# A change to a kernel

A Trainium2 kernel in raw Bass. Each change is traced through the code before it is run; then its result is given, and at the end why.

## The inputs

From the reference program:

~~~python
kernel_name = 'mk_perceiver_d1_seqx_r4_973fd2'
~~~

The reference program's inputs, by name, type and shape:

~~~text
x: float32 [16, 64, 512]
ctx_1024: float32 [16, 1601, 256]
L0_xattn_Wq: float32 [512, 512]
L0_xattn_bq: float32 [512]
L0_xattn_Wk: float32 [256, 512]
L0_xattn_bk: float32 [512]
L0_xattn_Wv: float32 [256, 512]
L0_xattn_bv: float32 [512]
L0_xattn_Wkv_dca: float32 [256, 1024]
L0_xattn_bkv_dca: float32 [1024]
L0_xattn_qn_w: float32 [32]
L0_xattn_qn_b: float32 [32]
L0_xattn_kn_w: float32 [32]
L0_xattn_kn_b: float32 [32]
L0_xattn_kn_dca_w: float32 [32]
L0_xattn_kn_dca_b: float32 [32]
L0_xattn_Wo: float32 [512, 512]
L0_xattn_bo: float32 [512]
L0_attn_Wq: float32 [512, 512]
L0_attn_Wk: float32 [512, 128]
L0_attn_Wv: float32 [512, 128]
L0_attn_Wo: float32 [512, 512]
L0_ffn_w_gate_router: float32 [8, 512]
L0_ffn_w_gate_proj: float32 [8, 192, 512]
L0_ffn_w_up_proj: float32 [8, 192, 512]
L0_ffn_w_down_proj: float32 [8, 512, 192]
~~~

## The kernel

This version passes the check below. Parts that the changes do not touch are left out, as marked.

~~~python
from contextlib import ExitStack
import concourse.bass as bass
from concourse import mybir
ALU = mybir.AluOpType
ACT = mybir.ActivationFunctionType
AX_X = mybir.AxisListType.X
F32 = mybir.dt.float32
F32R = mybir.dt.float32r
U32 = mybir.dt.uint32
I32 = mybir.dt.int32
P = 128
B, SQ, D = 16, 64, 512
SK, DC, DCA = 1601, 256, 16
H, HD = 16, 32
T = B * SQ
# ... lines 16 to 27 left out
TAIL_ROWS, DCA_ROWS = (0, 64), (DCA_ROW, 0)
# ... lines 29 to 32 left out
E_, F = 8, 192
# ... lines 34 to 37 left out
TILES = 2 * T // P + E_ - 1
SLOT_ROWS = (E_ + 1) * REGION
TOK, TOK_S, GAIN, WEIGHT, FIRST, HIGH, RSTD, SHIFT, ROW = range(D, D + 9)
PICK = 2
CONSTS = P + 2 * NT + 2 * E_ + 2 * TILES + 1
SPARE = 3 * T
# ... lines 44 to 60 left out
def transposes(pe, bank, src, ident, n=KD):
# ... lines 62 to 69 left out
def split_product(pe, bank, terms, exact=()):
# ... lines 71 to 80 left out
def rsqrt_refine(nc, dve, out, tmp, v, eps, seed, first, second, count):
    nc.vector.scalar_tensor_tensor(out=tmp, in0=v, scalar=eps, in1=seed, op0=ALU.add, op1=ALU.mult).then_inc(first, 1)
    dve.wait_ge(first, count)
    nc.vector.scalar_tensor_tensor(out=tmp, in0=tmp, scalar=-0.5, in1=seed, op0=ALU.mult, op1=ALU.mult).then_inc(second, 1)
    dve.wait_ge(second, count)
    return nc.vector.scalar_tensor_tensor(out=out, in0=tmp, scalar=1.5, in1=seed, op0=ALU.add, op1=ALU.mult)
# ... lines 87 to 90 left out
def load_context(sp, io, g, b, free=None):
# ... lines 92 to 98 left out
def prepare(nc, io, g, psum):
    with ExitStack() as ctx:
# ... lines 101 to 145 left out
        with nc.Block() as block:
# ... lines 147 to 234 left out
            def _(pool):
                pool.sem_inc(s["qsq"], 2)
                def square(i, u):
                    pool.wait_ge(s["qb"], done(i, u))
                    pool.wait_ge(s["qrd"], before(i, u))
                    nc.gpsimd.tensor_tensor(sq[:, u], qc[:, u], qc[:, u], ALU.mult).then_inc(s["qsq"], 1)
# ... lines 241 to 267 left out
            def _(dve):
# ... lines 269 to 288 left out
                def normalise_x(i, u):
                    t = i * 2 + u
                    dve.wait_ge(s["trx"], before(i, u))
                    nc.vector.tensor_scalar(xn[:, u], g.x[:, t, 0:D], mv[:, t, 0:1], rs[:].unsqueeze(2)[:, t, :],
                                            ALU.subtract, ALU.mult).then_inc(s["xn"], 1)
                def center(w):
                    rows, n = w.shape[0], w.shape[1] // HD
                    sums = msum[:].rearrange("p k h -> p (k h)")[0:rows, 0:n]
                    link(nc.vector.tensor_reduce(sums, head_view(w), AX_X, ALU.add))
                    link(nc.vector.scalar_tensor_tensor(out=head_view(w), in0=spread(sums, HD), scalar=-1.0 / HD,
                                                        in1=head_view(w), op0=ALU.mult, op1=ALU.add))
# ... lines 300 to 302 left out
                def score_range():
                    dve.wait_ge(s["norms"], 16)
                    for n in range(2):
                        last = nc.vector.tensor_tensor(cross[:, n], norms[:, 2:6, :], norms[:, n:n + 1, :].to_broadcast([1, 4, HD]),
                                                       ALU.mult)
                    link(last)
                    link(nc.vector.tensor_tensor(cross, cross, cross, ALU.mult))
                    nc.vector.tensor_reduce(peak[:], cross, AX_X, ALU.max)
                    link(nc.vector.tensor_reduce(power[:], cross, AX_X, ALU.add))
                    link(nc.vector.tensor_scalar(power[:, 0, 0:4:2], peak[:, 0, 0:4:2], 1.25 * HD / 15, None, ALU.mult))
# ... lines 313 to 336 left out
                def scale_heads(i, u):
# ... lines 338 to 342 left out
                    nc.vector.scalar_tensor_tensor(out=head_view(qn[:, u]), in0=head_view(qc[:, u]), scalar=HD ** 0.5,
                                                   in1=spread(qr[:, u], HD), op0=ALU.mult, op1=ALU.mult).then_inc(s["qm"], 1)
# ... lines 345 to 380 left out
            def _(pe):
# ... lines 382 to 388 left out
                def project(i, u, first=False):
                    pe.wait_ge(s["xe"], done(i, u))
                    pe.wait_ge(s["qb"], before(i, u))
                    for k in range(KD):
                        if first:
# ... lines 394 to 433 left out
def score_maxima(nc, io, g, psum):
    K_BANK, TR_BANK, S_BANK, M_BANK = 0, 1, 2, 4
    with ExitStack() as ctx:
# ... lines 437 to 466 left out
        with nc.Block() as block:
# ... lines 468 to 529 left out
            def _(dve):
                links = s["link"]
                def start(b):
                    nc.vector.memset(queries[:], 0.0).then_inc(s["clear"], 1)
                    dve.wait_ge(s["clear"], b + 1)
                    for i in range(4):
                        rows, at = slice(i * HD, (i + 1) * HD), slice(i * SQ, (i + 1) * SQ)
                        nc.vector.tensor_copy(queries[rows, :, at], g.q[rows, :, bass.ds(b * SQ, SQ)]).then_inc(s["q"], 1)
                    nc.vector.memset(best[:, 0], MASKED).then_inc(s["fresh"], 1)
                def chunk(b, c, w):
# ... lines 540 to 543 left out
                    nc.vector.tensor_tensor(sq[0:w], kc[0:w], kc[0:w], ALU.mult).then_inc(links, 1)
# ... lines 545 to 550 left out
                    nc.vector.scalar_tensor_tensor(out=head_view(kn[0:w]), in0=head_view(kc[0:w]), scalar=HD ** 0.5,
                                                   in1=spread(kr[0:w], HD), op0=ALU.mult, op1=ALU.mult).then_inc(s["km"], 1)
# ... lines 553 to 564 left out
                def finish(b):
                    dve.wait_ge(s["sc"], (b + 1) * (CH + 1))
                    reduce(best[:, 1], DCA).then_inc(s["second"], 1)
                    dve.wait_ge(s["second"], b + 1)
                    nc.vector.tensor_scalar(best[:], best[:], -1.0, None, ALU.mult).then_inc(s["neg"], 1)
# ... lines 570 to 572 left out
def cross_attention(nc, io, g, psum):
    K_BANK, V_BANK, TR_BANK, S_BANK, O_BANK = 0, 1, 2, 3, 7
    S_PLACES = (S_BANK, S_BANK + 2, V_BANK)
    with ExitStack() as ctx:
# ... lines 577 to 619 left out
        def batches(eng, name, first, steps):
            def run(guarded):
                first(guarded)
# ... lines 623 to 649 left out
        def normalise(b, wait, engine):
            for n, dst in enumerate((g.ctx, od)):
                engine.tensor_tensor(dst[:], o_sb[:, n, :, 0:HD], spread(rinv[:, n], HD), ALU.mult).then_inc(s["onp"], 1)
            wait.wait_ge(s["onp"], b * 2 + 2)
            engine.tensor_tensor(g.ctx[:], g.ctx[:], od[:], ALU.add).then_inc(s["on"], 1)
        with nc.Block() as block:
            @block.sync
            def _(sp):
                def second_values(i, half):
                    rows = slice(DCA_ROWS[half], DCA_ROWS[half] + DCA)
                    sp.wait_ge(s["pv"], unit(i, same_tail((TAIL, UNITS - 1)[half])))
                    sp.dma_start(g.v_last[rows, half, 1, :, 0:HD],
# ... lines 662 to 712 left out
            def _(act):
# ... lines 714 to 730 left out
                def k_evac(i, n):
# ... lines 732 to 734 left out
                    if tail(n):
                        for half, first in enumerate(TAIL_ROWS):
                            act.wait_ge(s["sc"], unit(i, same_tail((TAIL, UNITS - 1)[half])))
                            last = nc.scalar.activation(k32[:, 2 + half, :, first:first + LM], bank[:, :, first:first + LM],
# ... lines 739 to 743 left out
                def v_evac(i, n):
# ... lines 745 to 747 left out
                    if tail(n):
                        for half in range(2):
                            rows = slice(half * 64, half * 64 + 64)
                            act.wait_ge(s["pv"], unit(i, same_tail((TAIL, UNITS - 1)[half])))
                            last = nc.scalar.copy(g.v_last[rows, half, 0, :, 0:HD], bank[rows])
# ... lines 753 to 778 left out
                def first(guarded):
# ... lines 780 to 821 left out
                batches(act, "act", first, steps)
            @block.gpsimd
            def _(pool):
# ... lines 825 to 835 left out
                def square(i, n):
# ... lines 837 to 839 left out
                    nc.gpsimd.tensor_tensor(sq[:, buf(n)], kc[:, buf(n)], kc[:, buf(n)], ALU.mult).then_inc(s["ksq"], 1)
# ... lines 841 to 847 left out
                def first(guarded):
# ... lines 849 to 865 left out
                batches(pool, "pool", first, steps)
# ... lines 867 to 869 left out
            def _(dve):
# ... lines 871 to 882 left out
                def k_norm(i, n):
# ... lines 884 to 889 left out
                    nc.vector.scalar_tensor_tensor(out=head_view(kn[:, buf(n)]), in0=head_view(kc[:, buf(n)]),
                                                   scalar=HD ** 0.5, in1=spread(kr[:, buf(n)], HD),
                                                   op0=ALU.mult, op1=ALU.mult).then_inc(s["km"], 1)
                def queries(b, i, u, guarded):
                    dve.wait_ge(s["sc"], unit(i, u))
                    for rows, cols in blocks:
                        nc.vector.tensor_copy(g.qbd[rows, :, cols], g.q[rows, :, bass.ds(b * SQ, SQ)]).then_inc(s["qb"], 1)
# ... lines 897 to 899 left out
                def second_keys(i, half):
                    first = DCA_ROWS[half]
                    dve.wait_ge(s["sc"], unit(i, same_tail((TAIL, UNITS - 1)[half])))
                    nc.vector.tensor_copy(k32[:, 2 + half, :, first:first + DCA],
# ... lines 904 to 912 left out
                def first(guarded):
# ... lines 914 to 927 left out
                def first_norm(u):
# ... lines 929 to 932 left out
                    nc.vector.tensor_scalar(kc[:, u], g.x[:, u, 0:D], g.ln["mv"][:, u, 0:1], g.ln["rs"][:, u],
                                            ALU.subtract, ALU.mult).then_inc(s["wxn"], 1)
# ... lines 935 to 952 left out
                batches(dve, "dve", first, steps)
            @block.tensor
            def _(pe):
# ... lines 956 to 976 left out
                def scores(i, u, j, guarded, values_done=None, turned_done=None):
# ... lines 978 to 999 left out
                    for n in range(GROUPS):
                        for a in range(2):
                            rows = slice(a * 2 * HD, (a + 1) * 2 * HD)
                            last = pe.matmul(out[n][a], k32[rows, k_buf(u), n, :], g.qbd[rows, n, :],
# ... lines 1004 to 1032 left out
                def first(guarded):
# ... lines 1034 to 1080 left out
                batches(pe, "pe", first, steps)
# ... lines 1082 to 1085 left out
class Route:
    def __init__(self, nc, stack):
# ... lines 1088 to 1094 left out
        self.before = c[:, 0:P]
# ... lines 1096 to 1099 left out
        self.turns, self.firsts = c[:, at:at + TILES], c[:, at + TILES:at + 2 * TILES]
# ... lines 1101 to 1116 left out
        self.both = sb("both", [P, R, 2, E_])
# ... lines 1118 to 1127 left out
        self.tables = {name: sb(f"table_{name}", shape, dt) for name, shape, dt in (
            ("n", [P, E_], F32), ("over", [P, E_, REGION // P], F32), ("jump", [P, E_], F32), ("past", [P, TILES, E_], F32),
            ("expert", [P, TILES], F32), ("where", [P, TILES], F32), ("upper", [P, TILES], F32),
            ("lower", [P, TILES], F32), ("first", [P, TILES], I32), ("index", [P, TILES], I32))}
# ... lines 1132 to 1161 left out
    bank = psum[:, ROUTE, RANKS:RANKS + 3 * E_]
# ... lines 1163 to 1193 left out
def route_norm(nc, g, dve, i):
# ... lines 1195 to 1204 left out
    nc.vector.scalar_tensor_tensor(out=g.x[:, i * 2:i * 2 + 2, SHIFT], in0=r.mv[:, i, :, 0], scalar=-1.0, in1=rstd,
                                   op0=ALU.mult, op1=ALU.mult)
def route_sums(nc, g, dve, psum):
    r = g.route
    dve.wait_ge(r.s["columns"], 1)
    nc.vector.tensor_scalar(r.sums[:], psum[:, ROUTE, LOGITS:LOGITS + E_], -1.0, None, ALU.mult).then_inc(r.s["sums"], 1)
    r.link(dve, nc.vector.tensor_copy(r.count[:, 0], r.bases))
def route_logits(nc, g, dve, psum, i):
# ... lines 1213 to 1216 left out
    for u in range(2):
        last = nc.vector.scalar_tensor_tensor(out=r.logits[:, i, u], in0=r.sums[:], scalar=r.mv[:, i, u, 0:1],
                                              in1=psum[:, ROUTE, LOGITS + u * E_:LOGITS + (u + 1) * E_],
                                              op0=ALU.mult, op1=ALU.add)
    last.then_inc(r.s["logits"], 1)
def route_top(nc, g, dve, i):
# ... lines 1223 to 1230 left out
    nc.vector.tensor_tensor(r.gap_n[:, i], r.gap[:, i], g.x[:, i * 2:i * 2 + 2, RSTD], ALU.mult).then_inc(r.s["gap"], 1)
# ... lines 1232 to 1236 left out
    nc.vector.tensor_tensor(r.both[:, i], r.pick[:, i, 0], r.pick[:, i, 1], ALU.add).then_inc(r.s["both"], 1)
def route_rows(nc, g, dve, i):
# ... lines 1239 to 1245 left out
    r.link(dve, nc.vector.tensor_tensor(x[:, :, WEIGHT], r.ex[:, i], r.w1[:, i], ALU.mult))
    nc.vector.tensor_tensor(x[:, :, GAIN], r.w1[:, i], x[:, :, WEIGHT], ALU.subtract)
def route_place(nc, g, dve, psum, i):
    r = g.route
    dve.wait_ge(r.s["pf"], i + 1)
    bank = psum[:, ROUTE, RANKS:RANKS + 3 * E_]
# ... lines 1252 to 1254 left out
    for n in range(PICK):
        last = nc.vector.tensor_tensor(r.found[:, n], r.pick[:, i, n], r.rank[:, i], ALU.mult)
# ... lines 1257 to 1260 left out
def route_tables(nc, g, dve):
# ... lines 1262 to 1267 left out
    r.link(dve, nc.vector.tensor_scalar(t["jump"][:], t["n"][:], -float(P), float(REGION), ALU.mult, ALU.add))
    for e in range(1, E_):
        r.link(dve, nc.vector.tensor_tensor(t["n"][:, e:e + 1], t["n"][:, e:e + 1], t["n"][:, e - 1:e], ALU.add))
    r.link(dve, nc.vector.tensor_tensor(t["past"][:], t["n"][:].unsqueeze(1).to_broadcast([P, TILES, E_]),
                                        spread(r.turns, E_), ALU.is_le))
    r.link(dve, nc.vector.tensor_reduce(t["expert"][:], t["past"][:], AX_X, ALU.add))
    r.link(dve, nc.vector.tensor_tensor(t["past"][:], t["past"][:], t["jump"][:].unsqueeze(1).to_broadcast([P, TILES, E_]), ALU.mult))
    r.link(dve, nc.vector.tensor_reduce(t["where"][:], t["past"][:], AX_X, ALU.add))
    nc.vector.tensor_tensor(t["first"][:], t["where"][:], r.firsts, ALU.add)
# ... lines 1277 to 1280 left out
def self_attention(nc, io, g, psum):
    VW = HD + 1
    OP, TR, QB, KB, SB, PB = 0, 1, 2, 3, 4, 6
    r, R = g.route, ROUNDS
    with ExitStack() as ctx:
# ... lines 1286 to 1312 left out
        with nc.Block() as block:
# ... lines 1314 to 1334 left out
            def _(act):
# ... lines 1336 to 1350 left out
                def qv_evac(i, u):
# ... lines 1352 to 1357 left out
                    for b in range(2):
                        rows = slice(b * SQ, (b + 1) * SQ)
                        for r in range(2):
                            last = nc.scalar.copy(vv[rows, u, b ^ r, :, b, 0:HD], bank[rows, r])
# ... lines 1362 to 1405 left out
            def _(dve):
# ... lines 1407 to 1412 left out
                for n, dst in enumerate((g.ctx, g.od)):
                    nc.vector.tensor_tensor(dst[:], g.o_sb[:, n, :, 0:HD], spread(g.rinv[:, n], HD), ALU.mult).then_inc(s["last_np"], 1)
# ... lines 1415 to 1432 left out
                def norm(i, u):
# ... lines 1434 to 1438 left out
                    nc.vector.tensor_scalar(xn[:, u], g.x[:, i * 2 + u, 0:D], mv[:, u, 0:1], rs[:, u],
                                            ALU.subtract, ALU.mult).then_inc(s["xn"], 1)
                def keys(i, u):
# ... lines 1442 to 1444 left out
                    for n in range(KV):
                        rows = slice(n * HD, (n + 1) * HD)
                        last = nc.vector.tensor_copy(kT[rows, u, :, n, :], bank[rows])
                    last.then_inc(s["ke"], 1)
                def softmax(i, u):
                    dve.wait_ge(s["sp"], done(i, u))
                    dve.wait_ge(s["ex"], before(i, u))
                    nc.vector.scalar_tensor_tensor(
                        out=sm[:, u], in0=psum[:, SB:SB + 2, :].rearrange("p a (h t) -> p (a h) t", t=SQ), scalar=SCALE,
                        in1=mask[:].unsqueeze(1).to_broadcast([P, H, SQ]), op0=ALU.mult, op1=ALU.add).then_inc(s["sm"], 1)
# ... lines 1455 to 1459 left out
                def normalise(i, u):
# ... lines 1461 to 1468 left out
                    for a in range(2):
                        bank = psum[:, PB + a, 0:8 * VW].rearrange("p (h n) -> p h n", n=VW)
                        last = nc.vector.tensor_tensor(head_view(co[:, u])[:, 8 * a:8 * a + 8, :], bank[:, :, 0:HD],
                                                       spread(ri[:, u, 8 * a:8 * a + 8], HD), ALU.mult)
# ... lines 1473 to 1523 left out
            def _(pe):
# ... lines 1525 to 1570 left out
                def scores(i, u):
# ... lines 1572 to 1574 left out
                    for n in range(GROUPS):
                        for j in range(2):
                            rows = slice(j * SQ, (j + 1) * SQ)
                            out = psum[rows, SB + n // 2, :].rearrange("p (v b t) -> p v b t", v=KV, b=2)[:, :, n % 2, :]
                            last = pe.matmul(out, qT[:, u, n, rows], kT[:, u, j], start=True, stop=True)
# ... lines 1580 to 1591 left out
                def weighted(i, u):
# ... lines 1593 to 1598 left out
                    for p in range(PAIRS):
                        if p % 4 == 0:
                            pe.wait_ge(s[f"pe{p // 4}"], done(i, u))
                        for j in range(2):
                            rows = slice(j * SQ, (j + 1) * SQ)
                            last = pe.matmul(psum[rows, PB + p // 4, (p % 4) * 2 * VW:(p % 4 + 1) * 2 * VW], pT[:, u, p, rows],
# ... lines 1605 to 1660 left out
                        route_ranks(g, pe, psum, i - 1)
                    else:
                        route_columns(g, pe, psum)
                    out_product2(i, 0, more)
                    if more:
                        turn_x(i + 1, 0)
                    out_product2(i, 1, more)
                    if more:
                        turn_x(i + 1, 1)
                rounds(pe, steps)
def experts(nc, io, g, psum):
    TR, GU, HT, DN = 0, 2, 4, 6
    XB = 5
    with ExitStack() as ctx:
        def sb(name, shape, dt=F32):
            return ctx.enter_context(nc.sbuf_tensor(name, shape, dt))
        s = Sems(nc, ctx, "moe")
        w = ctx.enter_context(nc.sbuf_tensor("experts", [P, E_ * WBLOCK], F32R, side="right"))
        rest = ctx.enter_context(nc.sbuf_tensor("experts_rest", [P, 2, E_ // 2, D], F32R, side="right"))
        r, raws = g.route, [g.raw[:, n, :] for n in range(2)]
        rows = g.flat[:, 0:XB * ROW].rearrange("p (n d) -> p n d", n=XB)
        xn = g.flat[:, XB * ROW:XB * ROW + 2 * D].rearrange("p (n d) -> p n d", n=2)
        x_hi = sb("moe_xhi", [P, 2, KD, P], F32R)
        x_lo = sb("moe_xlo", [P, 2, KD, P], F32R)
        y = r.y
        total_1 = sb("moe_total", [P, D])
        total = [g.flat[:, XB * ROW + 2 * D:XB * ROW + 3 * D], total_1[:]]
        gate = sb("moe_g", [P, 2, F])
        hid = sb("moe_h", [P, 2, 2 * P])
        h_hi = sb("moe_hhi", [P, 2, 2, P], F32R)
        h_lo = sb("moe_hlo", [P, 2, 2, P], F32R)
        second = sb("moe_second", [P, TILES])
        weight = sb("moe_weight", [P, TILES])
        chosen = sb("moe_chosen", [P, TILES])
        at_first = sb("moe_at_first", [P, TILES], U32)
        at_second = sb("moe_at_second", [P, TILES], U32)
        t = r.tables
        def block(e, part):
            at = e * WBLOCK + part * WHALF
            return w[:, at:at + WHALF]
        ORDER = (0, 1, 1, 0, 1, 0, 1, 0)
        AFTER = (0, 0, 0, 1, 2, 4, 5, 6)
        LOADS = {5: 5, 6: 6, 8: 7}
        last = ROUNDS - 1
        def raw_turn(e):
            return 1 + sum(ORDER[n] == ORDER[e] for n in range(2, e)) + (ORDER[e] == 0)
        def table(eng, name, j, low, top):
            return eng.value_load(t[name][0:1, j:j + 1], min_val=low, max_val=top)
        with nc.Block() as blk:
            @blk.sync
            def _(sp):
                def load(e):
                    if e == 3:
                        sp.wait_ge(s["rest_lo"], 1)
                    else:
                        sp.wait_ge(s["wlo"], e if e == 2 else e - 1)
                    load_expert(sp, io, raws[ORDER[e]], e).then_inc(s[f"raw{ORDER[e]}"], 16)
                def rows_in(j):
                    first = table(sp, "first", j, 0, SLOT_ROWS - P)
                    if j >= XB:
                        sp.wait_ge(s["total"], j - XB + 1)
                    sp.dma_start(rows[:, j % XB, :], io["slots"][bass.ds(first, P), :]).then_inc(s[f"rows{j % XB}"], 16)
                sp.wait_ge(s["wlo"], 1)
                sp.dma_start(raws[0].rearrange("p (n d) -> p n d", d=D), io["wd_rest"]).then_inc(s["raw0"], 16)
                sp.wait_ge(s["tables"], 1)
                sp.wait_ge(r.s["slots"], 16 * ROUNDS * 2 * PICK)
                for j in range(XB):
                    rows_in(j)
                for e in range(2, 5):
                    load(e)
                for j in range(XB, TILES):
                    rows_in(j)
                    if j in LOADS:
                        load(LOADS[j])
                for n in range(2):
                    sp.wait_ge(s[f"first{n}"], 16 * ((TILES + 1 - n) // 2))
                    sp.wait_ge(s[f"second{n}"], 16 * ((TILES + 1 - n) // 2))
            @blk.gpsimd
            def _(pool):
                route_scatter(nc, io, g, pool, last)
# ... lines 1741 to 1755 stand in the diff
            @blk.scalar
            def _(act):
                def high(e):
                    if e >= 2:
                        act.wait_ge(s[f"raw{ORDER[e]}"], 16 * raw_turn(e))
                    nc.scalar.copy(block(e, 0), raws[ORDER[e]]).then_inc(s["whi"], 1)
                def x_norm(j):
                    act.wait_ge(s[f"rows{j % XB}"], 16 * (j // XB + 1))
                    if j >= 2:
                        act.wait_ge(s["tr"], j - 1)
                    row = rows[:, j % XB, :]
                    nc.scalar.activation(xn[:, j % 2], row[:, 0:D], ACT.Identity, bias=row[:, SHIFT:SHIFT + 1],
                                         scale=row[:, RSTD:RSTD + 1]).then_inc(s["xn"], 1)
                def x_high(j):
                    act.wait_ge(s["tr"], j + 1)
                    if j >= 2:
                        act.wait_ge(s["gu"], j - 1)
                    nc.scalar.copy(x_hi[:, j % 2], psum[:, TR + j % 2, :].rearrange("p (k t) -> p k t", k=KD)).then_inc(s["xhi"], 1)
                def silu(j):
                    act.wait_ge(s["gu"], j + 1)
                    if j >= 2:
                        act.wait_ge(s["hid"], j - 1)
                    nc.scalar.activation(gate[:, j % 2], psum[:, GU + j % 2, 0:F], ACT.Silu).then_inc(s["gate"], 1)
                def h_high(j):
                    act.wait_ge(s["th"], j + 1)
                    if j >= 2:
                        act.wait_ge(s["dn"], j - 1)
                    nc.scalar.copy(h_hi[:, j % 2], psum[:, HT + j % 2, 0:2 * P].rearrange("p (k t) -> p k t", k=2)).then_inc(s["hhi"], 1)
                def scale(j):
                    act.wait_ge(s["dn"], j + 1)
# ... lines 1786 to 1792 stand in the diff
                route_seed(nc, g, act, last)
                high(0)
                route_exp(nc, g, act, last)
                act.preload_act_table(ACT.Silu)
                high(1)
                act.wait_ge(s["raw0"], 16)
                nc.scalar.copy(rest[:, 0].rearrange("p n d -> p (n d)"), raws[0]).then_inc(s["rest_hi"], 1)
                x_norm(0)
                x_norm(1)
                x_high(0)
                x_high(1)
                for j in range(TILES + 1):
                    if 0 < j and j + 1 < TILES:
                        x_high(j + 1)
                    if j + 2 < TILES:
                        x_norm(j + 2)
                    if j < TILES:
                        silu(j)
                    if j:
                        scale(j - 1)
                    if j < TILES:
                        h_high(j)
                    for e in range(2, E_):
                        if AFTER[e] == j:
                            high(e)
            @blk.vector
            def _(dve):
                def x_low(j):
                    dve.wait_ge(s["xhi"], j + 1)
                    if j >= 2:
                        dve.wait_ge(s["gu"], j - 1)
                    nc.vector.tensor_tensor(x_lo[:, j % 2], psum[:, TR + j % 2, :].rearrange("p (k t) -> p k t", k=KD),
                                            x_hi[:, j % 2].bitcast(F32), ALU.subtract).then_inc(s["xlo"], 1)
                def weights(j):
                    dve.wait_ge(s[f"rows{j % XB}"], 16 * (j // XB + 1))
                    row = rows[:, j % XB, :]
                    expert = t["expert"][:, j:j + 1]
                    nc.vector.scalar_tensor_tensor(out=second[:, j:j + 1], in0=row[:, FIRST:FIRST + 1], scalar=expert,
                                                   in1=row[:, GAIN:GAIN + 1], op0=ALU.is_equal, op1=ALU.mult)
                    nc.vector.scalar_tensor_tensor(out=chosen[:, j:j + 1], in0=row[:, HIGH:HIGH + 1], scalar=expert,
                                                   in1=r.all_tokens, op0=ALU.is_equal, op1=ALU.mult).then_inc(s["chosen"], 1)
                    dve.wait_ge(s["chosen"], j + 1)
                    nc.vector.tensor_tensor(at_first[:, j:j + 1], row[:, TOK:TOK + 1], chosen[:, j:j + 1], ALU.add)
                    nc.vector.scalar_tensor_tensor(out=at_second[:, j:j + 1], in0=chosen[:, j:j + 1], scalar=-2.0,
                                                   in1=row[:, TOK_S:TOK_S + 1], op0=ALU.mult, op1=ALU.add)
                    nc.vector.tensor_tensor(weight[:, j:j + 1], second[:, j:j + 1], row[:, WEIGHT:WEIGHT + 1], ALU.add)\
                        .then_inc(s["weight"], 1)
                def hidden(j):
                    dve.wait_ge(s["gate"], j + 1)
                    if j >= 2:
                        dve.wait_ge(s["th"], j - 1)
                    up = psum[:, GU + j % 2, F:2 * F]
                    nc.vector.tensor_tensor(hid[:, j % 2, 0:P], gate[:, j % 2, 0:P], up[:, 0:P], ALU.mult)
                    for n, name in enumerate(("lower", "upper")):
                        last_op = nc.vector.scalar_tensor_tensor(
                            out=hid[:, j % 2, P + n * 64:P + (n + 1) * 64], in0=gate[:, j % 2, P:F],
                            scalar=t[name][:, j:j + 1], in1=up[:, P:F], op0=ALU.mult, op1=ALU.mult)
                    last_op.then_inc(s["hid"], 1)
                def h_low(j):
                    dve.wait_ge(s["hhi"], j + 1)
                    if j >= 2:
# ... lines 1854 to 1859 stand in the diff
                        .then_inc(s["wlo"], 1)
                route_stats(nc, g, last, 1)
                route_norm(nc, g, dve, last)
                route_logits(nc, g, dve, psum, last)
                route_top(nc, g, dve, last)
                route_rows(nc, g, dve, last)
                route_place(nc, g, dve, psum, last)
                route_tables(nc, g, dve)
                dve.sem_inc(s["tables"], 1)
                low(0)
                low(1)
                x_low(0)
                x_low(1)
                dve.wait_ge(s["rest_hi"], 1)
                nc.vector.tensor_tensor(rest[:, 1].rearrange("p n d -> p (n d)"), raws[0],
                                        rest[:, 0].rearrange("p n d -> p (n d)").bitcast(F32), ALU.subtract).then_inc(s["rest_lo"], 1)
                for j in range(TILES):
                    weights(j)
                    hidden(j)
# ... lines 1879 to 1887 stand in the diff
                    pe.wait_ge(s["xn"], j + 1)
                    if j >= 2:
                        pe.wait_ge(s["xlo"], j - 1)
                    transposes(pe, psum[:, TR + j % 2, :], xn[:, j % 2, :], g.ident[:]).then_inc(s["tr"], 1)
                def gate_up(j, base, need):
                    pe.wait_ge(s["xhi"], j + 1)
                    pe.wait_ge(s["xlo"], j + 1)
                    pe.wait_ge(s["wlo"], need)
                    if j >= 2:
                        pe.wait_ge(s["hid"], j - 1)
                    terms = [(x_hi[:, j % 2, k, :], x_lo[:, j % 2, k, :], w[:, bass.ds(base + k * 2 * F, 2 * F)],
                              w[:, bass.ds(base + (WHALF + k * 2 * F), 2 * F)]) for k in range(KD)]
                    split_product(pe, psum[:, GU + j % 2, 0:2 * F], terms).then_inc(s["gu"], 1)
                def turn_hidden(j):
                    pe.wait_ge(s["hid"], j + 1)
                    if j >= 2:
                        pe.wait_ge(s["hlo"], j - 1)
                    transposes(pe, psum[:, HT + j % 2, :], hid[:, j % 2, :], g.ident[:], 2).then_inc(s["th"], 1)
                def down(j, base, at):
                    pe.wait_ge(s["hhi"], j + 1)
                    pe.wait_ge(s["hlo"], j + 1)
                    if j == 0:
                        pe.wait_ge(s["rest_hi"], 1)
# ... lines 1911 to 1916 stand in the diff
                             (h_hi[:, j % 2, 1, :], h_lo[:, j % 2, 1, :], hi[:, bass.ds(at, D)], lo[:, bass.ds(at, D)])]
                    split_product(pe, psum[:, DN + j % 2, :], terms).then_inc(s["dn"], 1)
                def steer(j):
                    e = table(pe, "index", j, 0, E_ - 1)
                    return e * WBLOCK, e % (E_ // 2) * D, e + 1 if j < E_ else E_
                for u in range(2):
                    route_turn(g, pe, last, u, psum[:, TR + u, :])
                for u in range(2):
                    route_product(g, pe, psum, last, u)
                route_ranks(g, pe, psum, last)
                pe.wait_ge(s["tables"], 1)
                held = [steer(0)]
                turn(0)
                for j in range(TILES + 1):
                    if j + 1 < TILES:
                        turn(j + 1)
                        held.append(steer(j + 1))
                    if j < TILES:
                        gate_up(j, held[j][0], held[j][2])
                    if j:
                        down(j - 1, held[j - 1][0], held[j - 1][1])
                    if j < TILES:
                        turn_hidden(j)
def build(nc, io):
    with ExitStack() as ctx:
        psum = ctx.enter_context(nc.psum_tensor("psum", [P, 8, 512], F32))
        class Shared:
            pass
        g = Shared()
        g.guards = {}
        def sb(stack, name, shape, dt=F32):
            return stack.enter_context(nc.sbuf_tensor(name, shape, dt))
        g.flat = sb(ctx, "x_sb", [P, NT * ROW])
        g.x = g.flat[:].rearrange("p (t d) -> p t d", d=ROW)
        g.ident = sb(ctx, "ident_sb", [P, P])
        g.cols = sb(ctx, "cols_sb", [P, 12])
        moe = ctx.enter_context(ExitStack())
        with ExitStack() as out_ctx:
            g.bo = sb(out_ctx, "bo_sb", [P, D])
            g.ctxT = sb(out_ctx, "ctxT", [P, 2, 2, T + SQ])
            g.wo = sb(out_ctx, "xa_wo", [P, KD, D])
            g.sa_wq = sb(out_ctx, "sa_wq", [P, KD, D])
            g.sa_wk = sb(out_ctx, "sa_wk", [P, KD, P])
            g.sa_wv = sb(out_ctx, "sa_wv", [P, KD, P])
            g.mask = sb(out_ctx, "mask", [P, SQ])
            g.sa_wo = sb(out_ctx, "sa_wo", [P, KD, D])
            g.kc = sb(out_ctx, "kc", [P, 3, D])
            g.o_sb = sb(out_ctx, "o_sb", [P, 2, PAIRS, VW1])
            g.rinv = sb(out_ctx, "rinv", [P, 2, PAIRS])
            g.od = sb(out_ctx, "od", [P, PAIRS, HD])
            g.ctx = sb(out_ctx, "ctx_sb", [P, PAIRS, HD])
            g.ln = {name: sb(out_ctx, f"sa_{name}", [P, 2, n]) for name, n in (("st", 6), ("mv", 2), ("rs", 1), ("rlog", 1), ("rseed", 1), ("rtmp", 1))}
            g.landed = [out_ctx.enter_context(nc.semaphore(f"context_{n}")) for n in range(len(LANDING) + 1)]
            with ExitStack() as xa:
                g.guard = sb(xa, "guard", [1, 1], I32)
                g.bk = sb(xa, "bk_sb", [P, D])
                g.wk_hi = sb(xa, "wk_hi", [P, KC, D], F32R)
                g.wk_lo = sb(xa, "wk_lo", [P, KC, D], F32R)
                g.wv_hi = sb(xa, "wv_hi", [P, KC, D], F32R)
                g.wv_lo = sb(xa, "wv_lo", [P, KC, D], F32R)
                g.q = sb(xa, "q_sb", [P, GROUPS, T])
                g.kd = sb(xa, "kd_sb", [P, GROUPS, B * DCA])
                g.y = sb(xa, "y_sb", [P, KC, LAST * P])
                g.y_tail = sb(xa, "y_tail", [P, KC, P])
                g.qbd = sb(xa, "qbd", [P, GROUPS, 2 * SQ])
                g.y_hi = sb(xa, "y_hi", [P, 3, KC, P], F32R)
                g.y_lo = sb(xa, "y_lo", [P, 3, KC, P], F32R)
                g.k32 = sb(xa, "k32", [P, 4, GROUPS, P])
                g.v = sb(xa, "v_sb", [P, VBUFS, H, VW1])
                g.v_last = sb(xa, "v_last", [P, 2, 2, H, VW1])
                prepare(nc, io, g, psum)
                score_maxima(nc, io, g, psum)
                cross_attention(nc, io, g, psum)
            g.route = Route(nc, moe)
            g.raw = moe.enter_context(nc.sbuf_tensor("expert_raw", [P, 2, WHALF], F32, side="right"))
            self_attention(nc, io, g, psum)
        experts(nc, io, g, psum)
def kernel(**inputs):
    import numpy as np
    import concourse.bacc as bacc
    from concourse.bass_utils import run_bass_kernel_spmd
    a = {k: np.asarray(v) for k, v in inputs.items()}
    f32 = np.float32
    G2 = PAIRS // 4
    kv_w = np.concatenate([a["L0_xattn_Wk"], a["L0_xattn_Wv"]], 1).reshape(DC, H, 2, HD)
    kv_b = np.concatenate([a["L0_xattn_bk"], a["L0_xattn_bv"]]).reshape(H, 2, HD)
    dca_w = a["L0_xattn_Wkv_dca"].reshape(DC, 2, D)
    dca_b = a["L0_xattn_bkv_dca"].reshape(2, D)
    def by_pair(v):
        return v.reshape((G2, 4, 2, HD) + v.shape[1:]).swapaxes(1, 2).reshape((KD, P) + v.shape[1:])
    rows = np.arange(P)
    tail_rows = [((rows >= first) & (rows < first + LM)).astype(f32) for first in TAIL_ROWS]
    dca_rows = [((rows >= first) & (rows < first + DCA)).astype(f32) for first in DCA_ROWS]
    cols = np.stack([np.tile(a[f"L0_xattn_{n}"], 4) for n in ("qn_w", "qn_b", "kn_w", "kn_b", "kn_dca_w", "kn_dca_b")]
                    + [tail_rows[0], dca_rows[0], np.full(P, HD * HEAD_EPS, f32), np.full(P, LN_EPS, f32),
                       tail_rows[1], dca_rows[1]], 1)
    context = a["ctx_1024"]
    tails = np.zeros((B // 2, DC, P), f32)
    for half, first in enumerate(TAIL_ROWS):
        tails[:, :, first:first + LM] = context[half::2, LAST * P:SM].transpose(0, 2, 1)
    wd = a["L0_ffn_w_down_proj"].transpose(0, 2, 1)
    gate_up = np.concatenate([a["L0_ffn_w_gate_proj"], a["L0_ffn_w_up_proj"]], 1).transpose(0, 2, 1)
    gate_up = gate_up.reshape(E_, KD, P, 2 * F).swapaxes(1, 2).reshape(E_, P, GATE_UP)
    tokens = np.arange(NT)[None] * P + rows[:, None]
    arrays = {
        "x": a["x"].reshape(T, D),
        "y": context[:, :SM].transpose(0, 2, 1),
        "y_tail": tails,
        "yd": context[:, SM:].transpose(2, 0, 1).reshape(DC, B * DCA),
        "wq": a["L0_xattn_Wq"], "bq": a["L0_xattn_bq"],
        "wk": kv_w[:, :, 0].reshape(DC, D), "wv": kv_w[:, :, 1].reshape(DC, D), "bk": kv_b[:, 0].reshape(D),
        "wkd": dca_w[:, 0], "wvd": dca_w[:, 1], "bkd": dca_b[0],
        "bv": np.concatenate([by_pair(kv_b[:, 1].reshape(D)), by_pair(dca_b[1])], 0).T,
        "wo": by_pair(a["L0_xattn_Wo"]), "bo": a["L0_xattn_bo"],
        "cols": cols,
        "norms": np.concatenate([a[f"L0_xattn_{n}"] for n in ("qn_w", "qn_b", "kn_w", "kn_b", "kn_dca_w", "kn_dca_b")])[None],
        "select": np.stack([np.ones(P), np.zeros(P), tail_rows[0], dca_rows[0], tail_rows[1], dca_rows[1]]).reshape(3, 2, P)
                    .swapaxes(0, 1).reshape(2, 3 * P).astype(f32),
        "ident": np.eye(P, dtype=f32),
        "mask": np.where(np.arange(SQ)[None] <= rows[:, None] % SQ, 0.0, MASKED).astype(f32),
        "sa_wq": a["L0_attn_Wq"].reshape(D, KV, 4, HD).swapaxes(1, 2).reshape(D, D),
        "sa_wk": a["L0_attn_Wk"], "sa_wv": a["L0_attn_Wv"],
        "sa_wo": a["L0_attn_Wo"].reshape(KV, 2, 2, HD, D).transpose(1, 0, 2, 3, 4).reshape(D, D),
        "wr": a["L0_ffn_w_gate_router"].T,
# ... lines 2041 to 2047 stand in the diff
                                   (np.stack([tokens, tokens + 2 * T], 2).reshape(P, 2 * NT), np.arange(E_), np.arange(E_) * REGION,
                                    np.arange(TILES), np.arange(TILES) * P, np.full(1, T))], 1),
    }
# ... lines 2051 to 2057 stand in the diff
    build(nc, io)
    r = run_bass_kernel_spmd(nc, [arrays], core_ids=[0])
    return r.results[0]["out_dram"][:T].reshape(B, SQ, D)
~~~

## The check

Each version is built for the chip and then run in the instruction-level simulator with its race detector on. The run must end, and the outputs must be finite and agree with the reference within bounds. A version can fail by a data race, a semaphore race, a deadlock, NaN or inf, wrong values, a read of memory that it has not written, or a refusal by the build. The simulator fills memory that was never written with NaN and refuses most reads of bytes that still belong to an earlier tile.

## Change 1, to the kernel above

~~~diff
--- before.py
+++ after.py
@@ -1741,15 +1741,12 @@
                 for j in range(TILES):
                     n = j % 2
                     pool.wait_ge(s["y"], j + 1)
-                    if j:
-                        pool.wait_ge(s[f"first{1 - n}"], 16 * ((j + 1) // 2))
                     nc.gpsimd.indirect_dma_start(
                         io["out"][:, :], bass.IndirectOffsetOnAxis(ap=at_first[:, j:j + 1], axis=0),
                         y[:, n, :], None).then_inc(s[f"first{n}"], 16)
-                    if j >= 2:
-                        pool.wait_ge(s[f"second{n}"], 16 * (j // 2))
-                    nc.gpsimd.tensor_tensor(total[n], y[:, n, :], rows[:, j % XB, 0:D], ALU.add).then_inc(s["total"], 1)
                     pool.wait_ge(s["total"], j + 1)
+                    if j:
+                        pool.wait_ge(s[f"first{1 - n}"], 16 * ((j + 1) // 2))
                     nc.gpsimd.indirect_dma_start(
                         io["out"][:, :], bass.IndirectOffsetOnAxis(ap=at_second[:, j:j + 1], axis=0),
                         total[n], None, compute_op=ALU.add).then_inc(s[f"second{n}"], 16)
@@ -1786,7 +1783,6 @@
                     act.wait_ge(s["weight"], j + 1)
                     if j >= 2:
                         act.wait_ge(s[f"first{j % 2}"], 16 * (j // 2))
-                        act.wait_ge(s["total"], j - 1)
                     nc.scalar.activation(y[:, j % 2], psum[:, DN + j % 2, :], ACT.Identity, scale=weight[:, j:j + 1]).then_inc(s["y"], 1)
                 route_evac(nc, g, act, last, 0, psum[:, TR, :])
                 route_evac(nc, g, act, last, 1, psum[:, TR + 1, :])
@@ -1854,6 +1850,12 @@
                         dve.wait_ge(s["dn"], j - 1)
                     nc.vector.tensor_tensor(h_lo[:, j % 2], psum[:, HT + j % 2, 0:2 * P].rearrange("p (k t) -> p k t", k=2),
                                             h_hi[:, j % 2].bitcast(F32), ALU.subtract).then_inc(s["hlo"], 1)
+                def add_rows(j):
+                    dve.wait_ge(s["dn"], j + 1)
+                    if j >= 2:
+                        dve.wait_ge(s[f"second{j % 2}"], 16 * (j // 2))
+                    nc.vector.scalar_tensor_tensor(out=total[j % 2], in0=psum[:, DN + j % 2, :], scalar=weight[:, j:j + 1],
+                                                   in1=rows[:, j % XB, 0:D], op0=ALU.mult, op1=ALU.add).then_inc(s["total"], 1)
                 def low(e):
                     dve.wait_ge(s["whi"], e + 1)
                     nc.vector.tensor_tensor(block(e, 1), raws[ORDER[e]], block(e, 0).bitcast(F32), ALU.subtract)\
@@ -1879,9 +1881,12 @@
                     if 0 < j and j + 1 < TILES:
                         x_low(j + 1)
                     h_low(j)
+                    if j:
+                        add_rows(j - 1)
                     for e in range(2, E_):
                         if AFTER[e] == j:
                             low(e)
+                add_rows(TILES - 1)
             @blk.tensor
             def _(pe):
                 def turn(j):
@@ -1911,6 +1916,7 @@
                         pe.wait_ge(s["rest_lo"], 1)
                     if j >= 2:
                         pe.wait_ge(s["y"], j - 1)
+                        pe.wait_ge(s["total"], j - 1)
                     hi, lo = (rest[:, n].rearrange("p n d -> p (n d)") for n in range(2))
                     terms = [(h_hi[:, j % 2, 0, :], h_lo[:, j % 2, 0, :], w[:, bass.ds(base + GATE_UP, D)],
                               w[:, bass.ds(base + (WHALF + GATE_UP), D)]),
@@ -2041,7 +2047,7 @@
         "experts": np.concatenate([gate_up, wd[:, 0:P]], 2),
         "wd_rest": np.concatenate([wd[:E_ // 2, P:F], wd[E_ // 2:, P:F]], 1).swapaxes(0, 1),
         "blank": np.stack([np.concatenate([np.zeros((P, D), f32)] + [np.broadcast_to(v, P)[:, None].astype(f32) for v in
-                                           (SPARE + rows, SPARE + (n + 1) * P + rows, 0, 0, -1, -1, 0, 0)], 1)
+                                           (SPARE + (n + 4) * P + rows, SPARE + n * P + rows, 0, 0, -1, -1, 0, 0)], 1)
                            for e in range(E_ + 1) for n in (e % 2 * 2, e % 2 * 2 + 1)]).reshape(E_ + 1, 2 * P, ROW),
         "route": np.concatenate([(rows[:, None] < rows[None]).astype(f32)]
                                 + [np.broadcast_to(v, (P, v.shape[-1])).astype(f32) for v in
@@ -2051,7 +2057,7 @@
     arrays = {f"in_{k}": np.ascontiguousarray(v) for k, v in arrays.items()}
     nc = bacc.Bacc("TRN2", target_bir_lowering=False, num_devices=1)
     io = {k[3:]: nc.dram_tensor(k, v.shape, F32, kind="ExternalInput").ap() for k, v in arrays.items()}
-    io["out"] = nc.dram_tensor("out_dram", (SPARE + 5 * P, D), F32, kind="ExternalOutput").ap()
+    io["out"] = nc.dram_tensor("out_dram", (SPARE + 8 * P, D), F32, kind="ExternalOutput").ap()
     io["slots"] = nc.dram_tensor("slots_dram", (SLOT_ROWS, ROW), F32, kind="Internal").ap()
     io["shift"] = nc.dram_tensor("shift_dram", (B, 2 * PAIRS, P), F32, kind="Internal").ap()
     io["vd"] = nc.dram_tensor("vd_dram", (B * DCA, D), F32, kind="Internal").ap()
~~~

### Trace

1. The hunks in order:
- Pool loop: the `first{1 - n}` wait moves from before the first scatter to before the second. The `total` add and its `second{n}` wait go.
- ACT `scale`: drops the `total` wait before it overwrites `y[:, j % 2]`.
- DVE: new `add_rows(j)` reads PSUM bank DN + j % 2 (6 or 7), `weight`, `rows`; writes `total[j % 2]`; waits `dn` and `second{j % 2}`; increments `total`.
- DVE loop: `add_rows(j - 1)` after `h_low(j)`, and `add_rows(22)` after the loop (TILES = 16 + 7 = 23).
- PE `down`: adds a wait on `total`, j - 1.
- `blank`: new padding indices for TOK and TOK_S.
- `out_dram`: grows from SPARE + 5P to SPARE + 8P rows.

2. What must the scatters order? `chosen` is T where HIGH equals the tile's expert, otherwise 0. A row not chosen gives at_first = token and at_second = token + 2T. A chosen row gives at_first = token + T and at_second = token. So out[token] receives a plain write from one expert's tile and an accumulate from the other's, and the write must land first. Tiles go in expert order, so the write, for the lower expert, belongs to an earlier tile. Before the second scatter Pool waits `first{1 - n}` at 16 * ((j + 1) // 2). j = 1: first0 ≥ 16, tile 0. j = 2: first1 ≥ 16, tile 1. j = 22: first1 ≥ 176, the eleven odd tiles through 21. Same-parity tiles are covered because `scale(j)` waited `first{j % 2}` ≥ 16 * (j // 2) and Pool waits `y` ≥ j + 1. Every earlier first write has landed before the accumulate.

3. The first scatters of j - 1 and j may now be in flight together. Can they share a row? Real tokens give distinct rows: token once, token + T once. Padding formerly wrote SPARE + rows in every tile, which would collide; now TOK is SPARE + (n + 4)P + rows with n from 0 to 3, changing with expert parity and with each half of the blank. This is the numbering that TOK_S has by n, and second scatters j - 1 and j were already unordered (only j - 2 was waited for). How blanks fill the regions is left out, but first padding now separates exactly where second padding does.

First padding uses blocks 4 to 7, second padding blocks 0 to 3, so they are disjoint. The greatest row is 3072 + 7 * 128 + 127 = 4095, inside 4096. The Trainium skill warns of repeated indices within one DMA: row p supplies `+ rows`, and real tokens lie below SPARE, so nothing new repeats. The returned slice is still [:T].

4. `y` reuse: its Pool reader `total` is gone, leaving the first DMA. `scale(j)` still waits for first(j - 2): j = 2 waits 16, j = 22 waits first0 ≥ 176. Dropping the `total` wait is matched by the removed reader.

5. `total` reuse: `add_rows(j)` overwrites what second(j - 2) reads. `second{j % 2}` ≥ 16 * (j // 2): j = 2 needs second0 ≥ 16; j = 22 needs 176, tiles 0 through 20. second(j) cannot be issued before `total` reaches j + 1, so no later increment can meet the wait.

total[0] is g.flat columns 3629 to 4140, formerly tiles 6 and 7 of x. Its first write follows dn(0), which descends from `rows_in(0)`, and SP issued that after waiting for every `r.s["slots"]` increment. The route scatters have therefore landed.

6. Operands of `add_rows`: in0 is [128, 512] fp32 PSUM, in1 [128, 512] SBUF, a [128, 1] SBUF scalar, fp32 SBUF output. VectorE may take one tensor from PSUM, and all SBUF operands start at partition 0.

Is `weight[:, j]` visible to the engine that wrote it? The Trainium skill says that the drain does not make a same-engine read-after-write safe. The wait `dn` ≥ j + 1 follows PE's wait `hlo` ≥ j + 1. That increment is on DVE's `h_low(j)`, later than `weights(j)` in a strict FIFO. A semaphore path closes it. `rows` landed under the DVE wait in `weights(j)`.

7. Row slots: `rows_in(j)` waits `total` ≥ j - XB + 1, now given by DVE. j = 5 waits 1: `add_rows(0)` has finished, and `dn` behind it covers `x_norm(0)`. `weights(0)` is earlier on DVE. The slot is free.

8. PSUM reuse: `down(j)` for j ≥ 2 waits `y` ≥ j - 1 and `total` ≥ j - 1, so both readers of bank DN + j % 2 for tile j - 2 are done. j = 2 needs add_rows(0); j = 22 needs 21, tile 20. PE never writes under the new read.

9. Two readers now share the bank. The Trainium skill says that ScalarE and VectorE reads of one bank and quadrant collide, read against read included. Are `scale(j - 1)` and `add_rows(j - 1)` ordered? In trip j ACT runs `scale(j - 1)` before `h_high(j)`; DVE runs `h_low(j)`, which waits `hhi` ≥ j + 1, before `add_rows(j - 1)`. That orders tiles 0 to 21.

Tile 22 has no following h_high. ACT's `scale(22)` waits dn ≥ 23, weight ≥ 23 and first0 ≥ 176. `add_rows(22)` waits dn ≥ 23 and second0 ≥ 176. Both read bank 6 and neither waits for the other. On the chip this can collide. Neither access changes a byte, so it is not an ordinary read/write race; whether the check counts two readers as a bank conflict is not shown. This stays an open risk.

10. Deadlock: DVE trip j ends waiting dn ≥ j, from PE trip j's `down(j - 1)`. That needs hlo(j - 1), y(j - 3) and total(j - 3), all from earlier trips. PE's `gate_up(j)` before it needs x_low(j), in DVE trip j - 1 ahead of `add_rows(j - 2)`. `low(e)` now sits behind add_rows: low(5) in trip 4 follows dn ≥ 4, given in PE trip 4, and gate_up(5) is in PE trip 5. low(7) in trip 6 follows dn ≥ 6 and serves gate_up(7).

Loads: load(5) follows rows_in(5), total ≥ 1, trip 1, and is needed in trip 4. load(7) follows rows_in(8), total ≥ 4, `add_rows(3)` in trip 4, and wlo ≥ 6 from low(5) in the same trip; it is needed in trip 6. Row data for `x_norm(j + 2)` in trip j needs add_rows(j - 3), DVE trip j - 2.

Pool waits `total` ≥ j + 1 after issuing first(j), and add_rows(j) needs only second(j - 2), already issued. The last add_rows(22) needs dn 23, from PE trip 23. No cycle.

11. Semaphores and values: `total` has one producer engine, DVE, in order. SP's last waits stay at 16 * 12 for parity 0 and 16 * 11 for parity 1. The sum weight * psum + row is the old y + row, up to rounding.

12. Weighing: buffer reuse, DRAM order and progress all close. The riskiest new access is the PSUM read in `add_rows`; `pe.wait_ge(s["total"], j - 1)` closes it against PE, and `h_low(j)`'s wait on `hhi` closes it against ACT except at tile 22. That remaining pair only reads, so a pass is expected, with a bank-conflict report as the main alternative.

Verdict before the run: it passes the check (chance of passing: 80 in 100).

### Result

The version failed with a data race.

~~~text
PsumBankConflict: PSUM bank conflict (core 0): DVE READ(psum) and the earlier Activation READ(psum) both use PSUM bank 6, partitions 0-31, and nothing orders them: the earlier instruction is Activation instruction #1569 and engine DVE is only synchronized with Activation instructions through #1568.
Prior Instruction I-23806 : ACT Activation wait:S[moe_first0]>=176 out=[dt.float32@route_y_set:[[1024, 128], [1, 512]]] in=[dt.float32@psum_set+3072:[[4096, 128], [1, 512]], 0, dt.float32@moe_weight_set+22:[[23, 128], [1, 1]], 0] func=ActivationFunctionType.Identity  update:S[moe_y]++1
Current Instruction I-24391 : DVE TensorScalarPtr wait:S[moe_second0]>=176 out=[dt.float32@x_sb_set+3624:[[4160, 128], [1, 512]]] in=[dt.float32@psum_set+3072:[[4096, 128], [1, 512]], dt.float32@moe_weight_set+22:[[23, 128], [1, 1]], dt.float32@x_sb_set+1040:[[4160, 128], [1, 512]]] op0=AluOpType.mult reverse0=False op1=AluOpType.add reverse1=False apply_transpose=False is_tensor_scalar_addr=False is_scalar_tensor_tensor=True is_tensor_tensor_scan=False negate_second_output=False  update:S[moe_total]++1
~~~

## Trying a fix

Step 9 found this pair. The message's Activation #1569 is `scale(22)`, waiting `moe_first0` >= 176; the DVE TensorScalarPtr is `add_rows(22)`, waiting `moe_second0` >= 176. Both read bank 6. The repair must supply the order that the absent next `h_high` would have given: a DVE wait on `y`.

~~~diff
--- before.py
+++ after.py
@@ -1887,4 +1887,5 @@
                         if AFTER[e] == j:
                             low(e)
+                dve.wait_ge(s["y"], TILES)
                 add_rows(TILES - 1)
             @blk.tensor
~~~

`y` reaches 23 only when `scale(22)` has finished its read of bank 6, so the DVE read follows it. Tiles 0 to 21 keep the order through `hhi`. `scale(22)` needs dn, weight and first0 at 176, none of which depends on `add_rows(22)`, so no cycle forms, and `y` has no later increment. The remaining risk is an overlap of the last scatters that the conflict hid; earlier tiles make that unlikely. Chance of passing: 90 in 100.

The patched version passed the check.

The pass confirms that the wait on `y` at `TILES` orders the last pair and that no further fault was hidden behind it in the check; the patched version was not run on a chip. The patch cures the fault and keeps the whole change. It gives up only the possible overlap of `scale(22)` and `add_rows(22)`.

## Why change 1 failed

The rule that decides the case is on the Trainium skill's PSUM page: two engines on one bank and quadrant at once collide, read against read included. Before the change ACT's `scale` was the only reader of the down products in the DN banks, and the add on Pool took `y` from SBUF, so this pair did not exist. That page measured wrong data and error 1004 when reads overlap, so on a chip this pair could give both if the two reads coincide; that is not run.

The trace in hindsight. Step 9 found the exact pair, its bank and its waits, then left it as "an open risk" because "whether the check counts two readers as a bank conflict is not shown". The check as described does not name bank conflicts, but step 9 had itself stated the rule that such reads collide, so the unordered pair was a fault by that rule and should have set the verdict. The remark that neither access changes a byte was beside the point. Step 12 then forecast a pass against its own unordered pair.

Step 5 has a wrong number. `total[0]` starts at XB * ROW + 2 * D, which is 5 * 521 + 1024 = 3629 only if ROW is 521; `range(D, D + 9)` makes ROW 520, so it is columns 3624 to 4135, as the message's `x_sb_set+3624` shows. These still lie in x's tiles 6 and 7, so the conclusion there is unchanged.

To carry over. When a change lets a second engine access a PSUM bank, even only to read, look for a semaphore path between the two engines' accesses on every trip, the last one included where the next trip's wait is missing, and treat an unordered pair on one bank and quadrant as a fault, two reads included.
